# A change to a kernel

A Trainium2 kernel in Tile for eight cores. Each change is traced through the code before it is run; then its result is given, and at the end why.

## The inputs

From the reference program:

~~~python
kernel_name = 'mk_conv_seq_d2_conv_nchw384_ce5685'
~~~

The reference program's inputs, by name, type and shape, before any split over the cores:

~~~text
x: bfloat16 [4, 384, 48, 48]
L0_conv_conv_w: bfloat16 [384, 1, 7, 7]
L0_conv_bn_gamma: bfloat16 [384]
L0_conv_bn_beta: bfloat16 [384]
L0_conv_bn_mean: bfloat16 [384]
L0_conv_bn_var: bfloat16 [384]
L0_conv_ln_gamma: bfloat16 [384]
L0_conv_ln_beta: bfloat16 [384]
L0_conv_qkv_w: bfloat16 [1152, 384]
L0_conv_qkv_b: bfloat16 [1152]
L0_conv_proj_w: bfloat16 [384, 384]
L0_conv_proj_b: bfloat16 [384]
L1_conv_dw_w: bfloat16 [384, 1, 7, 7]
L1_conv_dw_b: bfloat16 [384]
L1_conv_ln_g: bfloat16 [384]
L1_conv_ln_b: bfloat16 [384]
L1_conv_w1: bfloat16 [384, 1536]
L1_conv_b1: bfloat16 [1536]
L1_conv_grn_g: bfloat16 [1536]
L1_conv_grn_b: bfloat16 [1536]
L1_conv_w2: bfloat16 [1536, 384]
L1_conv_b2: bfloat16 [384]
~~~

## The kernel

This version passes the check below.

~~~python
import ml_dtypes
import numpy as np
import concourse.bass as bass
import concourse.tile as tile
from concourse import mybir
from concourse.libnrt import PhysicalAddress, get_dma_mask_from_physical, logical_to_physical_core_id
from concourse.kernels.custom_comms.mesh import tile_mesh_allgather_device
F32 = mybir.dt.float32
BF = mybir.dt.bfloat16
I32 = mybir.dt.int32
AF = mybir.ActivationFunctionType
ALU = mybir.AluOpType
AX = mybir.AxisListType
ET = mybir.EngineType
GROUPS = [list(range(8))]
C, NT, NQ, HD, CH = 384, 2304, 1152, 48, 384
SCALE = HD ** -0.5
SAFE = 60.0
def input_shard_spec():
    return {"x": (("core_a", "core_b"), None, None, None)}
def _bf(a):
    return np.ascontiguousarray(np.asarray(a, dtype=np.float32).astype(ml_dtypes.bfloat16))
def _tables():
    ident = np.eye(128, dtype=np.float32)
    perm = np.zeros((128, 3, 512), np.float32)
    for c in range(C):
        h, d = divmod(c, HD)
        perm[c % 128, c // 128, h * 64 + d] = 1.0
    sel = np.zeros((128, 128), np.float32)
    sel[48, 0:64] = 1.0
    sel[112, 64:128] = 1.0
    m32 = np.zeros((128, 32), np.float32)
    for p in range(128):
        m32[p, p % 32] = 1.0
    blk = np.zeros((128, 32), np.float32)
    blk[0:48, 0::2] = 1.0
    blk[64:112, 1::2] = 1.0
    misc = np.concatenate([ident, sel, m32, blk], axis=1)
    edge = np.zeros((2, 128, 8), np.float32)
    for h in range(2):
        for p in range(128):
            s = p // 32
            for r in range(3):
                edge[h, p, r] = float(h) if r < 3 - s else 1.0
            for r in range(8, 12):
                edge[h, p, r - 5] = float(1 - h) if r >= 11 - s else 1.0
            edge[h, p, 7] = 1.0 if p in (48, 112) else 0.0
    pair = np.zeros((8, 128, 8), np.float32)
    for k in range(8):
        pair[k, :, k] = 1.0
        pair[k, :, k ^ 1] = 1.0
    return misc, perm, edge, pair
def kernel(tc, ins, outs):
    nc = tc.nc
    x = ins["x"]
    out = outs[0]
    misc_n, perm_n, edge_n, pair_n = _tables()
    misc_d = nc.inline_tensor(_bf(misc_n), name="misc_c")
    perm_d = nc.inline_tensor(_bf(perm_n), name="perm_c")
    edge_d = nc.inline_tensor(edge_n, name="edge_c")
    pair_d = nc.inline_tensor(pair_n, name="pair_c")
    zero_d = nc.inline_tensor(_bf(np.zeros((128, 3, 240))), name="zero_c")
    yland = [nc.dram_tensor(f"yland{i}", [8, C, CH], BF) for i in range(3)]
    x1d = nc.dram_tensor("x1d", [C, 32, 48], BF)
    pid = nc.partition_id()
    h = pid % 2
    partner = nc.s_assert_within(pid + 1 - 2 * h, 0, 7)
    def crow(j):
        return lin((2 - j) * 8, (2 * j - 2) * 8)
    def lin(a, b):
        return a + h * b if b > 0 else (a if b == 0 else (a + b) + (1 - h) * (-b))
    def gtok(j, dr):
        return lin((16 - 8 * j + dr) * 48, (8 + 16 * j) * 48)
    def ltok(j, dr):
        return lin((16 - 8 * j + dr) * 48, (16 * j - 16) * 48)
    with (
        tc.sbuf_pool(name="sb", bufs=1) as sb,
        tc.sbuf_pool(name="wk", bufs=2) as wk,
    ):
        cur = {}
        pro = tc.psum_pool(name="pp", bufs=7)
        cur["pool"], cur["bufs"] = pro.__enter__(), 7
        def psS():
            return cur["pool"].tile([128, 2, 512], F32, name="psS", bufs=2)
        def psO():
            return cur["pool"].tile([128, 2, 512], F32, name="psO", bufs=1)
        def psM(dt=F32, shape=(128, 512)):
            return cur["pool"].tile(list(shape), dt, name="psM", bufs=cur["bufs"])
        nc.scalar.preload_act_table_set("natural_log_exp_and_others")
        x_sb = sb.tile([128, 3, NQ], BF, name="x_sb")
        x_ot = sb.tile([128, 3, NQ], BF, name="x_ot", tag="x1")
        xr = x[0].rearrange("(t p) h w -> p t (h w)", p=128)
        xg = x[0].rearrange("(g c) h w -> c g (h w)", c=32)
        misc = sb.tile([128, 320], BF, name="misc")
        ident, sel, m32, blk = misc[:, 0:128], misc[:, 128:256], misc[:, 256:288], misc[:, 288:320]
        edge = sb.tile([128, 8], F32, name="edge")
        pairm = sb.tile([128, 8], F32, name="pairm")
        wqkp = sb.tile([128, 3, 3, 512], BF, name="wqkp", tag="tW")
        wqT, wkT, perm = wqkp[:, 0], wqkp[:, 1], wqkp[:, 2]
        qkvw = sb.tile([96, 12, C], BF, name="qkvw", tag="tB")
        pw = sb.tile([128, 3, C], BF, name="pw", tag="pw")
        EARLY = [("L0_conv_ln_gamma", 3), ("L0_conv_ln_beta", 3), ("L0_conv_bn_gamma", 3), ("L0_conv_bn_beta", 3),
                 ("L0_conv_bn_mean", 3), ("L0_conv_bn_var", 3), ("L0_conv_proj_b", 3)]
        LATE = [("L1_conv_dw_b", 3), ("L1_conv_ln_g", 3), ("L1_conv_ln_b", 3), ("L1_conv_b2", 3), ("L1_conv_b1", 12),
                ("L1_conv_grn_g", 12), ("L1_conv_grn_b", 12)]
        PCOL = {}
        n0 = 8
        for nm, k in EARLY:
            PCOL[nm] = n0
            n0 += k
        n1 = 0
        for nm, k in LATE:
            PCOL[nm] = 36 + n1
            n1 += k
        prow0 = sb.tile([n0, 128], BF, name="prow0")
        prow1 = sb.tile([n1, 128], BF, name="prow1")
        prm = sb.tile([128, 36 + n1], F32, name="prm")
        grnb = sb.tile([128, 12], BF, name="grnb")
        vbp = sb.tile([128, 4], BF, name="vbp")
        pb = sb.tile([128, 3], F32, name="pb")
        def load_row(eng, nm, k, t, r0):
            eng.dma_start(out=t[r0 : r0 + k, :], in_=ins[nm].rearrange("(t p) -> t p", p=128))
        nc.vector.memset(prow0[0:8, :], 0.0)
        v_sb = sb.tile([128, 18, 8, 64], BF, name="v_sb", tag="tV")
        pwT = sb.tile([128, 4, C], BF, name="pwT")
        ones = sb.tile([128, 128], BF, name="ones")
        nc.scalar.dma_start(out=misc[:], in_=misc_d[:, :])
        for j in range(3):
            nc.sync.dma_start(out=x_sb[:, :, j * CH : (j + 1) * CH], in_=xr[:, :, bass.ds(gtok(j, 0), CH)])
        def load_taps(w, name, eng):
            t = sb.tile([128, 12, 56], BF, name="taps", tag="taps")
            nc.vector.memset(t[:], 0.0)
            wf = w.rearrange("(g c) o kh kw -> c g (o kh kw)", c=32)
            for s in range(4):
                eng.dma_start(out=t[32 * s : 32 * s + 32, :, 0 : 49 - 7 * s], in_=wf[:, :, 7 * s : 49])
            return t
        taps0 = load_taps(ins["L0_conv_conv_w"], "taps0", nc.scalar)
        nc.scalar.dma_start(out=qkvw[:], in_=ins["L0_conv_qkv_w"].rearrange("(j o) c -> o j c", o=96))
        xsl = []
        def xs_tile():
            t = sb.tile([128, 12, 12, 48], BF, name="xs", tag="xs", bufs=2)
            return t
        def load_xs0(j, engs):
            t = xs_tile()
            for s in range(4):
                if not isinstance(engs, (list, tuple)):
                    engs = [engs] * 4
                eng = engs[s]
                dst = t[32 * s : 32 * s + 32].rearrange("c g h w -> c g (h w)")
                if j < 2:
                    eng.dma_start(out=dst, in_=xg[:, :, bass.ds(gtok(j, s - 3), 576)])
                else:
                    if s < 3:
                        eng.dma_start(out=dst[:, :, 0 : (3 - s) * 48], in_=xg[:, :, bass.ds(h * ((37 + s) * 48), (3 - s) * 48)])
                    eng.dma_start(out=dst[:, :, (3 - s) * 48 : (11 - s) * 48], in_=xg[:, :, bass.ds(h * (40 * 48), 384)])
                    eng.dma_start(out=dst[:, :, (11 - s) * 48 :], in_=xg[:, :, bass.ds(8 * 48 + h * (36 * 48), (s + 1) * 48)])
            return t
        nc.vector.memset(ones[:], 1.0)
        nc.vector.memset(wqkp[:, 0:2], 0.0)
        nc.vector.memset(v_sb[:], 0.0)
        nc.vector.memset(v_sb[:, :, :, 48:49], 1.0)
        nc.vector.memset(pwT[:], 0.0)
        xs00 = load_xs0(0, [nc.sync, nc.scalar, nc.sync, nc.scalar])
        nc.gpsimd.dma_start(out=x_ot[:], in_=xr[:, :, bass.ds((1 - h) * NQ, NQ)])
        nc.gpsimd.dma_start(out=perm, in_=perm_d[:, :, :])
        r0 = 8
        for nm, k in EARLY:
            load_row(nc.sync, nm, k, prow0, r0)
            r0 += k
        qb = ins["L0_conv_qkv_b"]
        for i in range(2):
            nc.sync.dma_start(
                out=prow0[4 * i : 4 * i + 4, :].rearrange("r (s z) -> r s z", s=2)[:, :, 0:48],
                in_=qb[768 * i : 768 * i + 384].rearrange("(r s d) -> r s d", s=2, d=48))
        nc.sync.dma_start(out=edge[:], in_=edge_d[bass.ds(h, 1), :, :].rearrange("a p f -> p (a f)"))
        xs01 = load_xs0(1, nc.sync)
        nc.sync.dma_start(out=pw[:], in_=ins["L0_conv_proj_w"].rearrange("(j o) c -> o j c", o=128))
        nc.sync.dma_start(out=pairm[:], in_=pair_d[bass.ds(pid, 1), :, :].rearrange("a p f -> p (a f)"))
        r0 = 0
        for nm, k in LATE:
            load_row(nc.sync, nm, k, prow1, r0)
            r0 += k
        taps1 = load_taps(ins["L1_conv_dw_w"], "taps1", nc.sync)
        x1v = x1d[:, :, :].rearrange("(t p) h w -> p t (h w)", p=128)
        x1g = x1d[:, :, :].rearrange("(g c) h w -> c g (h w)", c=32)
        nc.sync.dma_start(out=x1v[:, :, 0:144], in_=zero_d[:, :, 0:144])
        nc.sync.dma_start(out=x1v[:, :, 27 * 48 :], in_=zero_d[:, :, :])
        eps6 = sb.tile([128, 2], F32, name="eps6")
        nc.vector.memset(eps6[:, 0:1], 1e-6)
        nc.vector.memset(eps6[:, 1:2], 1e-5)
        def P(nm, j):
            return prm[:, PCOL[nm] + j : PCOL[nm] + j + 1]
        def diag_part(wd, taps, k, eng):
            src = taps[:].rearrange("p g (a k) -> p (g a) k", a=2)[:, :, 0:7]
            eng.tensor_tensor(
                wd[:, 6 * k : 6 * k + 6],
                src[:, 6 * k : 6 * k + 6].unsqueeze(3).to_broadcast([128, 6, 7, 32]),
                m32.unsqueeze(1).unsqueeze(1).to_broadcast([128, 6, 7, 32]),
                ALU.mult,
            )
        wd0 = sb.tile([128, 24, 7, 32], BF, name="wd0", tag="wd0")
        for k in range(4):
            diag_part(wd0, taps0, k, nc.vector)
        bn = sb.tile([128, 9], F32, name="bn")
        def params0():
            pt0 = psM(BF, (128, 128))
            nc.tensor.transpose(pt0[:, 0:n0], prow0[:], ident[0:n0, 0:n0])
            nc.vector.tensor_copy(prm[:, 0:n0], pt0[:, 0:n0])
            nc.vector.tensor_copy(vbp[:], prm[:, 4:8])
            c_g, c_b, c_m, c_v = (PCOL["L0_conv_bn_" + n] for n in ("gamma", "beta", "mean", "var"))
            nc.scalar.activation(bn[:, 6:9], prm[:, c_v : c_v + 3], AF.Ln, bias=eps6[:, 1:2])
            nc.scalar.activation(bn[:, 6:9], bn[:, 6:9], AF.Exp, scale=-0.5)
            nc.vector.tensor_mul(bn[:, 0:3], bn[:, 6:9], prm[:, c_g : c_g + 3])
            nc.vector.tensor_mul(bn[:, 6:9], bn[:, 0:3], prm[:, c_m : c_m + 3])
            nc.vector.tensor_sub(bn[:, 3:6], prm[:, c_b : c_b + 3], bn[:, 6:9])
        wvT = sb.tile([128, 3, C], BF, name="wvT")
        def wtrans():
            for t in range(3):
                for i, dst in enumerate((wkT, wqT, wvT)):
                    b0 = {0: 4, 1: 0, 2: 8}[i]
                    pt = psM(BF, (128, 4, 96))
                    for j in range(4):
                        nc.tensor.transpose(pt[:, j, :], qkvw[:, b0 + j, 128 * t : 128 * t + 128], ident[0:96, 0:96])
                    if i < 2:
                        o = dst[:, t, :].rearrange("p (h z) -> p h z", z=64)[:, :, 0:48]
                        nc.scalar.copy(o, pt[:].rearrange("p j (s d) -> p (j s) d", s=2))
                    else:
                        nc.scalar.copy(dst[:, t, :], pt[:].rearrange("p j o -> p (j o)"))
        def run(*micro):
            for m in micro:
                for _, f in m:
                    f()
        class LN:
            def __init__(self, src, dst, gname, bname, main):
                self.src, self.dst, self.g, self.b, self.main = src, dst, gname, bname, main
                self.n = CH
            def s1(self):
                def mm(t):
                    if t == 0:
                        self.mu_ps = psM()
                        if callable(self.src):
                            self.src = self.src()
                    nc.tensor.matmul(self.mu_ps[:, 0:CH], ones[:], self.src[:, t, :], start=(t == 0), stop=(t == 2))
                    if t == 2:
                        mu = wk.tile([128, CH], BF, name="mu")
                        if self.main:
                            nc.vector.tensor_scalar(mu[:], self.mu_ps[:, 0:CH], 1.0 / C, None, ALU.mult)
                        else:
                            nc.scalar.activation(mu[:], self.mu_ps[:, 0:CH], AF.Copy, scale=1.0 / C)
                        self.xc = wk.tile([128, 3, CH], BF, name="xc", bufs=3)
                        nc.vector.tensor_tensor(self.xc[:], self.src, mu[:].unsqueeze(1).to_broadcast([128, 3, CH]), ALU.subtract)
                        self.sq = wk.tile([128, 3, CH], BF, name="sq", bufs=2)
                        if self.main:
                            nc.vector.tensor_tensor(self.sq[:], self.xc[:], self.xc[:], ALU.mult)
                        else:
                            nc.scalar.activation(self.sq[:], self.xc[:], AF.Square)
                return [(200, lambda t=t: mm(t)) for t in range(3)]
            def s2(self):
                def mm(t):
                    if t == 0:
                        self.v_ps = psM()
                    nc.tensor.matmul(self.v_ps[:, 0:CH], ones[:], self.sq[:, t, :], start=(t == 0), stop=(t == 2))
                return [(200, lambda t=t: mm(t)) for t in range(3)]
            def s3(self):
                def f():
                    xc, dst = self.xc, self.dst
                    lnv = wk.tile([128, CH], F32, name="lnv", bufs=1)
                    nc.scalar.activation(lnv[:], self.v_ps[:, 0:CH], AF.Ln, bias=eps6[:, 0:1], scale=1.0 / C)
                    rstd = wk.tile([128, CH], BF, name="rstd")
                    nc.scalar.activation(rstd[:], lnv[:], AF.Exp, scale=-0.5)
                    nc.vector.tensor_tensor(xc[:], xc[:], rstd[:].unsqueeze(1).to_broadcast([128, 3, CH]), ALU.mult)
                    eng = nc.vector if self.main else nc.gpsimd
                    for t in range(3):
                        eng.tensor_scalar(dst[:, t, :], xc[:, t, :], P(self.g, t), P(self.b, t), ALU.mult, ALU.add)
                return [(0, f)]
        WAIT = [(200, None)]
        def ln_fill(l):
            return l.s1() + WAIT * 9 + l.s2() + WAIT * 5 + l.s3()
        ORDER = [(0, 3), (1, 3)] + [(a, d) for a in range(2) for d in (2, 4, 1, 5, 0, 6)]
        def conv_part(acc, xin, wd, t, idx):
            av = acc[:, 0:CH].rearrange("p (r w) -> p r w", w=48)
            for i in idx:
                a, d = ORDER[i]
                off = d - 3
                j0, j1 = max(0, -off), 48 - max(0, off)
                for g4 in range(4):
                    g = 4 * t + g4
                    nc.tensor.matmul(
                        av[32 * g4 : 32 * g4 + 32, :, j0:j1],
                        wd[:, 2 * g + a, d, :],
                        xin[:, g, 4 * a : 4 * a + 8, j0 + off : j1 + off],
                        start=(i == 0),
                        stop=(i == len(ORDER) - 1),
                        tile_position=(0, 32 * g4),
                        skip_group_check=True,
                    )
        WARM = 18
        xn = sb.tile([128, 3, NT], BF, name="xn", tag="tA")
        zn = sb.tile([128, 3, NQ], BF, name="zn", tag="tZ")
        q_sb = sb.tile([128, 4, NQ], BF, name="q_sb", tag="tQ")
        k_sb = sb.tile([128, 4, NT], BF, name="k_sb", tag="tK")
        attn = sb.tile([128, 4, NQ], BF, name="attn")
        def sl(c):
            return slice(c * CH, (c + 1) * CH)
        def conv(xin, wd, t, evac):
            box = {}
            def f(i):
                if i == 0:
                    box["acc"] = psM()
                conv_part(box["acc"], xin(), wd, t, (i,))
                if i == 13:
                    evac(box["acc"][:, 0:CH])
            return [(200, lambda i=i: f(i)) for i in range(14)]
        def conv0(xin, zc, t):
            return conv(xin, wd0, t, lambda acc: nc.vector.tensor_scalar(
                zc()[:, t, :], acc, bn[:, t : t + 1], bn[:, 3 + t : 4 + t], ALU.mult, ALU.add))
        def accum(mms, evac):
            box = {}
            def f(i):
                if i == 0:
                    box["acc"] = psM()
                a, b = mms[i]
                nc.tensor.matmul(box["acc"][:, 0:CH], a, b, start=(i == 0), stop=(i == len(mms) - 1))
                if i == len(mms) - 1:
                    evac(box["acc"][:, 0:CH])
            return [(200, lambda i=i: f(i)) for i in range(len(mms))]
        def kproj(r, c, act=False):
            def evac(acc):
                if act:
                    nc.scalar.activation(k_sb[:, r, sl(c)], acc, AF.Identity, bias=edge[:, 7:8])
                else:
                    nc.vector.tensor_scalar(k_sb[:, r, sl(c)], acc, edge[:, 7:8], None, ALU.add)
            return accum([(wkT[:, t, 128 * r : 128 * r + 128], xn[:, t, sl(c)]) for t in range(3)], evac)
        def qproj(r, q):
            ts = [t for t in range(3) if 96 * r < 128 * t + 128 and 96 * r + 96 > 128 * t]
            return accum(
                [(wqT[:, t, 128 * r : 128 * r + 128], xn[:, t, sl(q)]) for t in range(3)]
                + [(perm[:, t, 128 * r : 128 * r + 128], zn[:, t, sl(q)]) for t in ts],
                lambda acc: nc.vector.tensor_scalar(q_sb[:, r, sl(q)], acc, prm[:, r : r + 1], None, ALU.add))
        def vproj(kt):
            return accum(
                [(xn[:, t, 128 * kt : 128 * kt + 128], wvT[:, t, :]) for t in range(3)],
                lambda acc: nc.vector.tensor_copy(v_sb[:, kt, :, 0:48], acc.rearrange("p (h d) -> p h d", d=48)))
        lns = []
        for c in range(6):
            src = x_sb if c < 3 else x_ot
            lns.append(LN(src[:, :, sl(c % 3)], xn[:, :, sl(c)], "L0_conv_ln_gamma", "L0_conv_ln_beta", False))
        NV = 4
        zc0 = wk.tile([128, 3, CH], BF, name="zc")
        lz = LN(zc0[:], zn[:, :, sl(0)], "L0_conv_ln_gamma", "L0_conv_ln_beta", False)
        cv = [conv0(lambda: xs00, lambda: zc0, t) for t in range(3)]
        L = lns
        def kp(c):
            return kproj(0, c, act=True)
        def vp(*ks):
            for k in ks:
                run(vproj(k))
        with tc.manual_schedule(engines={ET.PE}):
            warm = psM()
            for i in range(WARM):
                nc.tensor.matmul(warm[:, 0:512], ones[:], wqkp[:, 0, 0, :], start=True, stop=True)
            wtrans()
            run(L[0].s1(), L[1].s1(), L[0].s2(), L[2].s1())
            params0()
            run(L[0].s3(), L[1].s2(), L[1].s3(), L[2].s2(), L[2].s3(), kp(0), kp(1), cv[0], kp(2), L[3].s1(), cv[1], L[3].s2(), L[3].s3())
            run(L[4].s1(), cv[2], L[4].s2(), L[4].s3(), L[5].s1(), lz.s1(), kp(3), L[5].s2(), kp(4), lz.s2(), lz.s3(), L[5].s3())
            vp(*range(NV))
            run(kp(5), qproj(0, 0))
        w1 = sb.tile([128, 3, 1536], BF, name="w1", tag="tB")
        nc.sync.dma_start(out=w1[:], in_=ins["L1_conv_w1"].rearrange("(t p) f -> p t f", p=128))
        pt1 = psM(BF, (128, 128))
        nc.tensor.transpose(pt1[:, 0:n1], prow1[:], ident[0:n1, 0:n1])
        nc.vector.tensor_copy(prm[:, 36 : 36 + n1], pt1[:, 0:n1])
        nc.vector.tensor_copy(grnb[:], prm[:, PCOL["L1_conv_grn_b"] : PCOL["L1_conv_grn_b"] + 12])
        wd1 = sb.tile([128, 24, 7, 32], BF, name="wd1")
        def pw_tr(r):
            box = {}
            def f(j):
                if j == 0:
                    box["pt"] = psM(BF, (128, 3, 128))
                pt = box["pt"]
                for s in range(2):
                    c0 = 96 * r + 48 * s
                    nc.tensor.transpose(pt[64 * s : 64 * s + 48, j, :], pw[:, j, c0 : c0 + 48], ident)
                if j == 2:
                    for s in range(2):
                        nc.vector.tensor_copy(pwT[64 * s : 64 * s + 48, r, :], pt[64 * s : 64 * s + 48].rearrange("p j o -> p (j o)"))
            return [(200, lambda j=j: f(j)) for j in range(3)]
        def pbias():
            def f():
                acc = psM()
                for t in range(3):
                    for r in range(4):
                        nc.tensor.matmul(acc[:, t : t + 1], pwT[:, r, 128 * t : 128 * t + 128], vbp[:, r : r + 1], start=(r == 0), stop=(r == 3))
                c0 = PCOL["L0_conv_proj_b"]
                nc.vector.tensor_tensor(pb[:], acc[:, 0:3], prm[:, c0 : c0 + 3], ALU.add)
            return [(600, f)]
        x1 = sb.tile([128, 3, NQ], BF, name="x1", tag="x1")
        def proj(q, t):
            return accum(
                [(pwT[:, r, 128 * t : 128 * t + 128], attn[:, r, sl(q)]) for r in range(4)],
                lambda acc: nc.vector.scalar_tensor_tensor(
                    x1[:, t, sl(q)], acc, pb[:, t : t + 1], x_sb[:, t, sl(q)], ALU.add, ALU.add))
        pro.__exit__(None, None, None)
        main = tc.psum_pool(name="ps", bufs=1, reuse_waits="tile")
        cur["pool"], cur["bufs"] = main.__enter__(), 2
        LAG = 2
        NOW = 10 ** 6
        BATCH = 600
        def attention(units, fillers, rate):
            steps = [(q, r, kt) for (q, r) in units for kt in range(18)]
            flat = [(dl, c, f) for dl, m in fillers for c, f in m]
            for k in range(len(flat) - 2, -1, -1):
                flat[k] = (min(flat[k][0], flat[k + 1][0]),) + flat[k][1:]
            pend, late = {}, []
            budget, fi, n, av, last, i = 0.0, 0, len(steps), 0, -9, 0
            O = None
            while True:
                if i < n:
                    q, r, kt = steps[i]
                    S = psS()
                    for par in range(2):
                        b = 64 * par
                        for c in range(2):
                            k0 = 128 * kt + 64 * c
                            nc.tensor.matmul(
                                S[64 * c : 64 * c + 64, par, 0:CH],
                                k_sb[b : b + 64, r, k0 : k0 + 64],
                                q_sb[b : b + 64, r, sl(q)],
                                start=True, stop=True, tile_position=(b, 64 * c),
                            )
                    pt = wk.tile([128, 2, CH], BF, name="pt", bufs=6)
                    nc.scalar.activation(pt[:], S[:, :, 0:CH], AF.Exp, scale=SCALE)
                    pend[i] = pt
                done = 0
                while av < n and av <= i - LAG and done < 2:
                    q, r, kt = steps[av]
                    if kt == 0 and i < last + 3:
                        break
                    if kt == 0:
                        O = psO()
                    pt = pend.pop(av)
                    for half in range(2):
                        for par in range(2):
                            nc.tensor.matmul(
                                O[64 * par : 64 * par + 64, half, 0:CH],
                                v_sb[64 * half : 64 * half + 64, kt, 2 * r + par, :],
                                pt[64 * half : 64 * half + 64, par, :],
                                start=(kt == 0), stop=(kt == 17), tile_position=(64 * half, 64 * par),
                            )
                    if kt == 17:
                        last = i
                        o0 = wk.tile([128, CH], F32, name="o0", bufs=1)
                        nc.vector.tensor_copy(o0[:], O[:, 0, 0:CH])
                        ou = wk.tile([128, CH], BF, name="ou")
                        nc.vector.tensor_tensor(ou[:], o0[:], O[:, 1, 0:CH], ALU.add)
                        def norm(q=q, r=r, ou=ou):
                            bc = psM()
                            nc.tensor.matmul(bc[:, 0:CH], sel, ou[:], start=True, stop=True)
                            rec = wk.tile([128, CH], F32, name="rec", bufs=1)
                            nc.vector.reciprocal(rec[:], bc[:, 0:CH])
                            nc.vector.tensor_tensor(attn[:, r, sl(q)], ou[:], rec[:], ALU.mult)
                        late.append((i + 3, norm))
                    av += 1
                    done += 1
                while late and late[0][0] <= i:
                    late.pop(0)[1]()
                budget += rate
                forced = fi < len(flat) and flat[fi][0] <= i
                if budget >= BATCH or forced:
                    while fi < len(flat) and (flat[fi][0] <= i or budget >= flat[fi][1] > 0 or flat[fi][1] == 0):
                        _, c, f = flat[fi]
                        budget -= c
                        if f is not None:
                            f()
                        fi += 1
                    budget = max(budget, -600.0)
                i += 1
                if av == n and not late and fi == len(flat):
                    break
        bx = {}
        def do(f):
            return (NOW, [(0, f)])
        def mask_slot2(t):
            for i, rr in enumerate((0, 1, 2, 8, 9, 10, 11)):
                nc.gpsimd.tensor_scalar(t[:, :, rr, :], t[:, :, rr, :], edge[:, i : i + 1], None, ALU.mult)
        def start_slot2():
            bx["xs2"] = load_xs0(2, nc.sync)
        def zc_new(k):
            bx["zc%d" % k] = wk.tile([128, 3, CH], BF, name="zc")
        kmx = sb.tile([128, 9], F32, name="kmx")
        bsq = {}
        def bound_sq(i):
            def f():
                t = wk.tile([128, 4, CH], BF, name="bsq", bufs=1)
                src = k_sb[:, :, sl(i)] if i < 6 else q_sb[:, :, sl(i - 6)]
                nc.gpsimd.tensor_tensor(t[:], src, src, ALU.mult)
                bsq[i] = t
            return do(f)
        def bound(i):
            def f():
                acc = psM()
                for r in range(4):
                    nc.tensor.matmul(acc[32 * r : 32 * r + 32, 0:CH], blk, bsq[i][:, r], start=True, stop=True, tile_position=(0, 32 * r))
                nc.vector.reduce_max(kmx[:, i : i + 1], acc[:, 0:CH], axis=AX.X)
            return (NOW, [(200, f)])
        fill = []
        for kt in range(NV, 18):
            fill.append((kt, vproj(kt)))
        for r in range(1, 4):
            for c in range(6):
                fill.append((18 * r + 3 * c - 3, kproj(r, c)))
                if c == 0:
                    fill.append((18 * r - 3, qproj(r, 0)))
        fill.append(do(lambda: zc_new(1)))
        for t in range(3):
            fill.append((NOW, conv0(lambda: xs01, lambda: bx["zc1"], t)))
        l1 = LN(lambda: bx["zc1"][:], zn[:, :, sl(1)], "L0_conv_ln_gamma", "L0_conv_ln_beta", True)
        fill += [do(start_slot2), bound_sq(0), (NOW, l1.s1() + WAIT)]
        for r in range(4):
            fill.append((NOW, pw_tr(r)))
        fill.append((NOW, l1.s2() + WAIT))
        fill.append((NOW, pbias() + WAIT * 3 + l1.s3()))
        fill += [bound(0), bound_sq(1), (NOW, WAIT * 10)]
        for r in range(4):
            fill.append((72 + 18 * r - 3, qproj(r, 1)))
        fill += [bound(1), do(lambda: mask_slot2(bx["xs2"])), bound_sq(2), do(lambda: zc_new(2))]
        for t in range(3):
            m = conv0(lambda: bx["xs2"], lambda: bx["zc2"], t)
            fill.append((NOW, m[0:7]))
            fill.append(do(lambda t=t: diag_part(wd1, taps1, t, nc.gpsimd)))
            fill.append((NOW, m[7:14]))
            fill += [bound(2 + t), bound_sq(3 + t)]
        l2 = LN(lambda: bx["zc2"][:], zn[:, :, sl(2)], "L0_conv_ln_gamma", "L0_conv_ln_beta", True)
        fill += [(NOW, l2.s1() + WAIT * 6), bound(5), bound_sq(6), (NOW, l2.s2() + WAIT * 5 + l2.s3()),
                 do(lambda: diag_part(wd1, taps1, 3, nc.gpsimd)), (NOW, WAIT * 6)]
        for r in range(4):
            fill.append((NOW if r else 144 - 3, qproj(r, 2)))
        fill += [bound(6), bound_sq(7), (NOW, WAIT * 12), bound(7), bound_sq(8), (NOW, WAIT * 14), bound(8)]
        bad_i = sb.tile([1, 1], I32, name="bad_i")
        def verdict():
            mm = wk.tile([128, 4], F32, name="mm")
            nc.vector.reduce_max(mm[:, 0:1], kmx[:, 0:6], axis=AX.X)
            nc.vector.reduce_max(mm[:, 1:2], kmx[:, 6:9], axis=AX.X)
            nc.vector.tensor_tensor(mm[:, 2:3], mm[:, 0:1], mm[:, 1:2], ALU.mult)
            ind = wk.tile([128, 1], BF, name="ind")
            nc.vector.tensor_scalar(ind[:], mm[:, 2:3], float((SAFE / SCALE) ** 2), None, ALU.is_lt)
            acc = psM()
            nc.tensor.matmul(acc[0:1, 0:1], ind[:], ones[:, 0:1], start=True, stop=True)
            nc.vector.tensor_scalar(bad_i[:], acc[0:1, 0:1], -1.0, 128.0, ALU.mult, ALU.add)
        fill.append((NOW, [(300, verdict)]))
        UNITS = [(q, r) for q in range(3) for r in range(4)]
        FIRST = 9
        with tc.manual_schedule(engines={ET.PE, ET.Activation, ET.Pool}):
            attention(UNITS[:FIRST], fill, 380.0)
        bad = nc.values_load(bad_i[0:1, 0:1], min_val=0, max_val=128)
        with tc.If(bad > 0):
            for r in range(4):
                for qt in range(9):
                    qs = slice(qt * 128, qt * 128 + 128)
                    mc = wk.tile([128, 128], BF, name="mc")
                    nc.vector.memset(mc[:], 0.0)
                    for s in range(2):
                        b = 64 * s
                        mx = wk.tile([128, 8], F32, name="mx")
                        for c in range(6):
                            acc = psM()
                            nc.tensor.matmul(acc[:, 0:CH], q_sb[b : b + 64, r, qs], k_sb[b : b + 64, r, sl(c)], start=True, stop=True, tile_position=(b, 0))
                            nc.vector.reduce_max(mx[:, c : c + 1], acc[:, 0:CH], axis=AX.X)
                        nc.vector.reduce_max(mx[:, 6:7], mx[:, 0:6], axis=AX.X)
                        nc.vector.tensor_scalar(mc[:, 48 + b : 49 + b], mx[:, 6:7], -1.0, None, ALU.mult)
                    acc = psM()
                    nc.tensor.matmul(acc[:, 0:128], mc[:], ident, start=True, stop=True)
                    nc.vector.tensor_tensor(q_sb[:, r, qs], q_sb[:, r, qs], acc[:, 0:128], ALU.add)
            attention(UNITS[:FIRST], [], 0.0)
        ss = sb.tile([128, 3, 12], F32, name="ss")
        yn = sb.tile([128, 3, NQ], BF, name="yn", tag="tZ")
        def x1_store(q):
            nc.sync.dma_start(out=x1v[:, :, bass.ds(ltok(q, 3), CH)], in_=x1[:, :, sl(q)])
        def load_xs1(q):
            t = xs_tile()
            for s in range(4):
                nc.sync.dma_start(out=t[32 * s : 32 * s + 32].rearrange("c g h w -> c g (h w)"),
                                  in_=x1g[:, :, bass.ds(ltok(q, s), 576)])
            return t
        bnd = sb.tile([128, 2, 3, 144], BF, name="bnd", tag="pw")
        evh = sb.tile([128, 8, 864], BF, name="evh", tag="tA")
        xs1 = {}
        def halo():
            nc.gpsimd.tensor_copy(bnd[:, 0], x1[:, :, 0:144])
            nc.gpsimd.tensor_copy(bnd[:, 1], x1[:, :, 240:384])
            tile_mesh_allgather_device(tc, evh[:], bnd[:].rearrange("p a b c -> p (a b c)"), "R p f -> S p R f", replica_groups=GROUPS)
            ev = evh[:].rearrange("p r (e x) -> p (r e) x", e=2)
            nc.sync.dma_start(out=x1v[:, :, bass.ds(lin(27 * 48, -27 * 48), 144)],
                              in_=ev[:, bass.ds(partner * 2 + h, 1), :].rearrange("p e (t n) -> p (e t) n", t=3))
        zb = {}
        def zc_get(q):
            if q not in zb:
                zb[q] = wk.tile([128, 3, CH], BF, name="zc")
            return zb[q]
        def conv1(q, t):
            return conv(lambda: xs1[q], wd1, t, lambda acc: nc.vector.tensor_scalar(
                zc_get(q)[:, t, :], acc, P("L1_conv_dw_b", t), None, ALU.add))
        fill = []
        for q in (0, 1):
            for t in range(3):
                fill.append((3 + 3 * q + t, proj(q, t)))
            fill.append((8, [(0, lambda q=q: x1_store(q))]))
            if q == 0:
                fill.append((8, [(0, halo)]))
        fill.append((9, [(0, lambda: xs1.update({0: load_xs1(0)}))]))
        fill.append((NOW, WAIT * 80))
        for t in range(3):
            fill.append((NOW, conv1(0, t)))
        lb = LN(lambda: zc_get(0)[:], yn[:, :, sl(0)], "L1_conv_ln_g", "L1_conv_ln_b", True)
        fill.append((NOW, ln_fill(lb)))
        w2 = sb.tile([128, 12, C], BF, name="w2", tag="tW")
        nc.sync.dma_start(out=w2[:], in_=ins["L1_conv_w2"].rearrange("(t p) f -> p t f", p=128))
        with tc.manual_schedule(engines={ET.PE, ET.Activation}):
            attention(UNITS[FIRST:], fill, 500.0)
        for t in range(3):
            run(proj(2, t))
        x1_store(2)
        hha = sb.tile([128, 6, NQ], BF, name="hha", tag="tK")
        hhb = sb.tile([128, 6, NQ], BF, name="hhb", tag="tV")
        H = lambda f, s: (hha if f < 6 else hhb)[:, f % 6, s]
        junk = sb.tile([128, CH], BF, name="junk")
        for q in (1, 2):
            xs1[q] = load_xs1(q)
            for t in range(3):
                run(conv1(q, t))
            l = LN(zc_get(q)[:], yn[:, :, sl(q)], "L1_conv_ln_g", "L1_conv_ln_b", True)
            run(l.s1(), l.s2(), l.s3())
        for q in range(3):
            s = sl(q)
            for f in range(12):
                acc = psM()
                for t in range(3):
                    nc.tensor.matmul(acc[:, 0:CH], w1[:, t, 128 * f : 128 * f + 128], yn[:, t, s], start=(t == 0), stop=(t == 2))
                nc.scalar.activation(H(f, s), acc[:, 0:CH], AF.Gelu, bias=P("L1_conv_b1", f))
                nc.vector.scalar_tensor_tensor(
                    junk[:], H(f, s), 1.0, H(f, s), ALU.mult, ALU.mult, accum_out=ss[:, q, f : f + 1])
        gs = sb.tile([128, 12], F32, name="gs")
        nc.vector.tensor_tensor(gs[:], ss[:, 0], ss[:, 1], ALU.add)
        nc.vector.tensor_tensor(gs[:], gs[:], ss[:, 2], ALU.add)
        evg = sb.tile([128, 8, 12], F32, name="evg")
        tile_mesh_allgather_device(tc, evg[:], gs[:], "R p f -> S p R f", replica_groups=GROUPS)
        gt = sb.tile([128, 8, 12], F32, name="gt")
        nc.vector.tensor_tensor(gt[:], evg[:], pairm[:].unsqueeze(2).to_broadcast([128, 8, 12]), ALU.mult)
        gx = sb.tile([128, 12], F32, name="gx")
        nc.vector.reduce_sum(gx[:], gt[:].rearrange("p r f -> p f r"), axis=AX.X)
        nc.scalar.activation(gx[:], gx[:], AF.Sqrt)
        onef = sb.tile([128, 128], F32, name="onef")
        nc.vector.memset(onef[:], 1.0)
        gm_ps = psM()
        nc.tensor.matmul(gm_ps[:, 0:12], onef[:], gx[:], start=True, stop=True)
        gm = sb.tile([128, 1], F32, name="gm")
        nc.vector.reduce_sum(gm[:], gm_ps[:, 0:12], axis=AX.X)
        nc.vector.tensor_scalar(gm[:], gm[:], 1.0 / 1536, 1e-6, ALU.mult, ALU.add)
        nc.vector.reciprocal(gm[:], gm[:])
        cg = PCOL["L1_conv_grn_g"]
        mul = sb.tile([128, 12], F32, name="mul")
        nc.vector.scalar_tensor_tensor(mul[:], gx[:], gm[:], prm[:, cg : cg + 12], ALU.mult, ALU.mult)
        nc.vector.tensor_scalar(mul[:], mul[:], 1.0, None, ALU.add)
        w2s = sb.tile([128, 12, C], BF, name="w2s", tag="wd0")
        for f in range(12):
            nc.vector.tensor_scalar(w2s[:, f, :], w2[:, f, :], mul[:, f : f + 1], None, ALU.mult)
        b2 = sb.tile([128, 3], F32, name="b2")
        for t in range(3):
            acc = psM()
            for f in range(12):
                nc.tensor.matmul(acc[:, 0:1], w2[:, f, 128 * t : 128 * t + 128], grnb[:, f : f + 1], start=(f == 0), stop=(f == 11))
            nc.vector.tensor_tensor(b2[:, t : t + 1], acc[:, 0:1], P("L1_conv_b2", t), ALU.add)
        ypc = []
        y = sb.tile([128, 3, 3, CH], BF, name="y", tag="tQ")
        for q in range(3):
            s = sl(q)
            yt = y[:, q]
            for t in range(3):
                acc = psM()
                for f in range(12):
                    nc.tensor.matmul(acc[:, 0:CH], w2s[:, f, 128 * t : 128 * t + 128], H(f, s), start=(f == 0), stop=(f == 11))
                nc.vector.scalar_tensor_tensor(
                    yt[:, t, :], acc[:, 0:CH], b2[:, t : t + 1], x1[:, t, s], ALU.add, ALU.add)
            ypc.append(yt)
        lv = [yl[:, :, :].rearrange("r (t p) n -> r p t n", p=128) for yl in yland]
        ob = out[:, :, :, :].rearrange("b c (e h) w -> b e c (h w)", e=2)
        with tc.collective(replica_groups=GROUPS, shared_outs=[yl[:, :, :] for yl in yland], sems=3) as cc:
            for arm in tc.SwitchCoreId([ET.Pool], n=128):
                me = arm.logical % 8
                base = arm.logical - me
                def phys(r):
                    return logical_to_physical_core_id(base + r, arm.node_id_4, trn_type="TRN2")
                if me:
                    dst = PhysicalAddress.from_phys(phys(0), node_id=arm.node_id_4)
                    mask = get_dma_mask_from_physical(arm.pa.phys, phys(0))
                    for q in range(3):
                        cc.remote_dma(lv[q][me], ypc[q], remote_sem=cc.sems[q], pid=dst.pnc, routing_id=dst.rid, dma_engine_mask=mask)
                else:
                    cc.wait_entry_barrier(synchronizes=[yl[:, :, :] for yl in yland])
                    total = sum(get_dma_mask_from_physical(phys(r), phys(0)).bit_count() for r in range(1, 8))
                    for q in range(3):
                        nc.gpsimd.dma_start(out=lv[q][0], in_=ypc[q])
                        cc.wait_inc(cc.sems[q], total, acquire=[yland[q][:, :, :]])
                        for e in range(2):
                            c0 = (16 - 8 * q + e * (16 * q - 16)) * 48
                            nc.gpsimd.dma_start(
                                out=ob[:, e, :, c0 : c0 + CH],
                                in_=yland[q][:, :, :].rearrange("(b e) c n -> e b c n", e=2)[e])
        main.__exit__(None, None, None)
~~~

## The check

Each version is built for the chip and then run in the instruction-level simulator with its race detector on. The run must end, and the outputs must be finite and agree with the reference within bounds. A version can fail by a data race, a semaphore race, a deadlock, NaN or inf, wrong values, a read of memory that it has not written, or a refusal by the build. The simulator fills memory that was never written with NaN and refuses most reads of bytes that still belong to an earlier tile. Tile gives a tile its slot at its first write; tiles of one tag take their slots in the order in which the code first writes them, while other ready work may be reordered; a deadlock over slots is found when the kernel is built. The race detector takes semaphore waits and drains, with what follows from them, as order. Queue order serves between TensorE's matmuls and transposes, except in the row-tile case below; on another engine it does not order a compute instruction's write after an earlier compute instruction's read, whatever the distance. It also counts as data races, when nothing orders them, two engines on one PSUM bank and 32-partition quadrant, reads included; two matmuls from different row tiles of one tiling mode into one bank and quadrant; and two Pool instructions in which different Q7 cores both read or both write the same 16 partitions, the cores being counted from each operand's start partition. A wait on an engine's compute instruction covers its earlier compute instructions. Most reads of SBUF or PSUM bytes last written under another tensor's name are refused, padding included.

## Change 1, to the kernel above

~~~diff
--- before.py
+++ after.py
@@ -273,9 +273,13 @@
                     for t in range(3):
                         eng.tensor_scalar(dst[:, t, :], xc[:, t, :], P(self.g, t), P(self.b, t), ALU.mult, ALU.add)
                 return [(0, f)]
-        WAIT = [(200, None)]
+        WAIT = [(0, None)]
+        def mark(k):
+            return [(0, k)]
+        def after(k, n):
+            return [(0, (k, n))]
         def ln_fill(l):
-            return l.s1() + WAIT * 9 + l.s2() + WAIT * 5 + l.s3()
+            return l.s1() + mark("a") + after("a", 9) + l.s2() + mark("b") + after("b", 4) + l.s3()
         ORDER = [(0, 3), (1, 3)] + [(a, d) for a in range(2) for d in (2, 4, 1, 5, 0, 6)]
         def conv_part(acc, xin, wd, t, idx):
             av = acc[:, 0:CH].rearrange("p (r w) -> p r w", w=48)
@@ -409,9 +413,20 @@
         BATCH = 600
         def attention(units, fillers, rate):
             steps = [(q, r, kt) for (q, r) in units for kt in range(18)]
-            flat = [(dl, c, f) for dl, m in fillers for c, f in m]
+            nst = len(steps)
+            flat = [(min(dl, nst - 4), c, f) for dl, m in fillers for c, f in m]
             for k in range(len(flat) - 2, -1, -1):
                 flat[k] = (min(flat[k][0], flat[k + 1][0]),) + flat[k][1:]
+            cum = [0.0]
+            for _, c, _f in flat:
+                cum.append(cum[-1] + c)
+            marks = {}
+            def needed(i):
+                best = 0.0
+                for k in range(fi, len(flat)):
+                    if k + 1 == len(flat) or flat[k + 1][0] != flat[k][0]:
+                        best = max(best, (cum[k + 1] - cum[fi]) / max(1, flat[k][0] - i))
+                return best
             pend, late = {}, []
             budget, fi, n, av, last, i = 0.0, 0, len(steps), 0, -9, 0
             O = None
@@ -465,16 +480,23 @@
                     done += 1
                 while late and late[0][0] <= i:
                     late.pop(0)[1]()
-                budget += rate
-                forced = fi < len(flat) and flat[fi][0] <= i
-                if budget >= BATCH or forced:
-                    while fi < len(flat) and (flat[fi][0] <= i or budget >= flat[fi][1] > 0 or flat[fi][1] == 0):
-                        _, c, f = flat[fi]
-                        budget -= c
-                        if f is not None:
-                            f()
+                budget += max(rate, needed(i))
+                if budget >= BATCH or i >= n or (fi < len(flat) and flat[fi][0] <= i):
+                    while fi < len(flat):
+                        dl, c, f = flat[fi]
+                        if isinstance(f, tuple):
+                            if i < marks.get(f[0], -99) + f[1] and i < n and dl > i:
+                                break
+                        else:
+                            if budget < c and i < n and dl > i:
+                                break
+                            budget -= c
+                            if isinstance(f, str):
+                                marks[f] = i
+                            elif f is not None:
+                                f()
                         fi += 1
-                    budget = max(budget, -600.0)
+                    budget = max(min(budget, 300.0), -600.0)
                 i += 1
                 if av == n and not late and fi == len(flat):
                     break
@@ -505,38 +527,67 @@
                 nc.vector.reduce_max(kmx[:, i : i + 1], acc[:, 0:CH], axis=AX.X)
             return (NOW, [(200, f)])
         fill = []
+        A = lambda m: fill.append((NOW, m))
         for kt in range(NV, 18):
             fill.append((kt, vproj(kt)))
+        A(mark("k"))
+        fill.append(do(lambda: zc_new(1)))
+        kq = [[kproj(r, c) for c in range(6)] for r in range(4)]
         for r in range(1, 4):
             for c in range(6):
-                fill.append((18 * r + 3 * c - 3, kproj(r, c)))
+                fill.append((18 * r + 3 * c - 3, kq[r][c]))
                 if c == 0:
                     fill.append((18 * r - 3, qproj(r, 0)))
-        fill.append(do(lambda: zc_new(1)))
-        for t in range(3):
-            fill.append((NOW, conv0(lambda: xs01, lambda: bx["zc1"], t)))
+            if r < 3:
+                A(conv0(lambda: xs01, lambda: bx["zc1"], r - 1))
+            if r == 3:
+                A(conv0(lambda: xs01, lambda: bx["zc1"], 2))
         l1 = LN(lambda: bx["zc1"][:], zn[:, :, sl(1)], "L0_conv_ln_gamma", "L0_conv_ln_beta", True)
-        fill += [do(start_slot2), bound_sq(0), (NOW, l1.s1() + WAIT)]
+        fill += [do(start_slot2), bound_sq(0)]
+        A(l1.s1() + mark("l"))
         for r in range(4):
-            fill.append((NOW, pw_tr(r)))
-        fill.append((NOW, l1.s2() + WAIT))
-        fill.append((NOW, pbias() + WAIT * 3 + l1.s3()))
-        fill += [bound(0), bound_sq(1), (NOW, WAIT * 10)]
-        for r in range(4):
-            fill.append((72 + 18 * r - 3, qproj(r, 1)))
-        fill += [bound(1), do(lambda: mask_slot2(bx["xs2"])), bound_sq(2), do(lambda: zc_new(2))]
-        for t in range(3):
-            m = conv0(lambda: bx["xs2"], lambda: bx["zc2"], t)
-            fill.append((NOW, m[0:7]))
-            fill.append(do(lambda t=t: diag_part(wd1, taps1, t, nc.gpsimd)))
-            fill.append((NOW, m[7:14]))
-            fill += [bound(2 + t), bound_sq(3 + t)]
+            A(pw_tr(r))
+        A(after("l", 8) + l1.s2() + mark("m"))
+        A(pbias())
+        A(after("m", 4) + l1.s3() + mark("n"))
+        fill += [bound(0), bound_sq(1), do(lambda: mask_slot2(bx["xs2"])), do(lambda: zc_new(2))]
+        m0 = [conv0(lambda: bx["xs2"], lambda: bx["zc2"], t) for t in range(3)]
+        A(after("n", 6))
+        fill.append((72 - 2, qproj(0, 1)))
+        A(bound(1)[1])
+        fill.append(bound_sq(2))
+        A(m0[0])
+        fill.append(do(lambda: diag_part(wd1, taps1, 0, nc.gpsimd)))
+        fill.append((90 - 2, qproj(1, 1)))
+        A(bound(2)[1])
+        fill.append(bound_sq(3))
+        A(m0[1])
+        fill.append(do(lambda: diag_part(wd1, taps1, 1, nc.gpsimd)))
+        A(bound(3)[1])
+        fill.append(bound_sq(4))
+        fill.append((108 - 2, qproj(2, 1)))
+        A(m0[2])
         l2 = LN(lambda: bx["zc2"][:], zn[:, :, sl(2)], "L0_conv_ln_gamma", "L0_conv_ln_beta", True)
-        fill += [(NOW, l2.s1() + WAIT * 6), bound(5), bound_sq(6), (NOW, l2.s2() + WAIT * 5 + l2.s3()),
-                 do(lambda: diag_part(wd1, taps1, 3, nc.gpsimd)), (NOW, WAIT * 6)]
-        for r in range(4):
-            fill.append((NOW if r else 144 - 3, qproj(r, 2)))
-        fill += [bound(6), bound_sq(7), (NOW, WAIT * 12), bound(7), bound_sq(8), (NOW, WAIT * 14), bound(8)]
+        A(mark("c") + after("c", 3) + l2.s1() + mark("d"))
+        A(bound(4)[1])
+        fill.append(bound_sq(5))
+        fill.append((126 - 2, qproj(3, 1)))
+        A(after("d", 8) + l2.s2() + mark("e"))
+        A(bound(5)[1])
+        A(after("e", 4) + l2.s3() + mark("f"))
+        fill.append(do(lambda: diag_part(wd1, taps1, 2, nc.gpsimd)))
+        fill.append(do(lambda: diag_part(wd1, taps1, 3, nc.gpsimd)))
+        A(after("f", 6))
+        fill.append((138, qproj(0, 2)))
+        for r in range(1, 4):
+            A(qproj(r, 2))
+        fill += [bound_sq(6)]
+        A(mark("g") + after("g", 7))
+        fill += [bound(6), bound_sq(7)]
+        A(mark("g2") + after("g2", 7))
+        fill += [bound(7), bound_sq(8)]
+        A(mark("g3") + after("g3", 7))
+        A(bound(8)[1])
         bad_i = sb.tile([1, 1], I32, name="bad_i")
         def verdict():
             mm = wk.tile([128, 4], F32, name="mm")
@@ -552,7 +603,7 @@
         UNITS = [(q, r) for q in range(3) for r in range(4)]
         FIRST = 9
         with tc.manual_schedule(engines={ET.PE, ET.Activation, ET.Pool}):
-            attention(UNITS[:FIRST], fill, 380.0)
+            attention(UNITS[:FIRST], fill, 330.0)
         bad = nc.values_load(bad_i[0:1, 0:1], min_val=0, max_val=128)
         with tc.If(bad > 0):
             for r in range(4):
@@ -609,7 +660,8 @@
             if q == 0:
                 fill.append((8, [(0, halo)]))
         fill.append((9, [(0, lambda: xs1.update({0: load_xs1(0)}))]))
-        fill.append((NOW, WAIT * 80))
+        fill.append((9, mark("h")))
+        fill.append((NOW, after("h", 24)))
         for t in range(3):
             fill.append((NOW, conv1(0, t)))
         lb = LN(lambda: zc_get(0)[:], yn[:, :, sl(0)], "L1_conv_ln_g", "L1_conv_ln_b", True)
@@ -617,7 +669,7 @@
         w2 = sb.tile([128, 12, C], BF, name="w2", tag="tW")
         nc.sync.dma_start(out=w2[:], in_=ins["L1_conv_w2"].rearrange("(t p) f -> p t f", p=128))
         with tc.manual_schedule(engines={ET.PE, ET.Activation}):
-            attention(UNITS[FIRST:], fill, 500.0)
+            attention(UNITS[FIRST:], fill, 300.0)
         for t in range(3):
             run(proj(2, t))
         x1_store(2)
~~~

### Trace

1. Hunks in order.
   - `WAIT` becomes zero-cost. `mark` puts a string and `after` puts a tuple in the function place, and `ln_fill` uses them. No memory is touched.
   - `attention` head: deadlines are capped at `nst - 4`; `cum`, `marks` and `needed` are added.
   - `attention` drain loop: new break rules, and budget capped to the range -600 to 300.
   - First filler list: reordered. It touches the order of users of psM (2 slots), `bsq` (1 slot), `zc` (2), `xs` (2), and the Pool order of `mask_slot2`, `bound_sq` and `diag_part`.
   - Rates: 380 to 330, and 500 to 300.
   - Second filler list: 80 waits become `mark("h")` and `after("h", 24)`.

2. Python validity of the new loop. `needed` closes over `fi`, which is assigned below its definition but before its first call, `budget += max(rate, needed(i))`. For `attention(UNITS[:FIRST], [], 0.0)`, `flat` is empty, so `cum` is `[0.0]`, the range in `needed` is empty and `best` is 0.0. `A(bound(1)[1])` takes the micro list out of `(NOW, [(200, f)])`. Strings and tuples are never called, because both are tested before `f()`. `A` closes over `fill`; it is not called after `fill` is rebound for the second list.

3. Does the drain loop terminate, and can it stall for ever? Every deadline is at most `nst - 4`: 158 for 162 steps, 50 for 54. At i = 158 each break needs `dl > i`, which is false, so the rest drains. While stalled at an `after`, the budget is cut to 300; the next step gives 300+330 = 630, or 300+300 = 600, both at least 600, so the loop is entered again. The costliest micro, `pbias` at 600, costs no more than `BATCH`. The exit condition `fi == len(flat)` is reached.

4. Are operands of S written in time? S of step i is issued at the head of iteration i, and fillers with deadline d run by the end of iteration d.
   - First trip: `kproj(1,0)` and `qproj(1,0)` have deadline 15, needed at 18. `kproj(1,1)` has 18, needed at 21.
   - Middle: `qproj(0,1)` has 70, needed at 72; then 88 for 90, 106 for 108 and 124 for 126.
   - Last: `qproj(0,2)` has 138, needed at 144. `qproj(1..3, 2)` are capped to 158 and serve the second attention.
   - `vproj(kt)` has deadline kt; its AV runs no earlier than iteration kt+2.
   
   The backward minimum keeps list order, so nothing is overtaken.

5. Are operands of the fillers produced earlier in the list? `qproj(r,1)` reads `zn` chunk 1, written by `l1.s3`, which stands before `qproj(0,1)`. `qproj(r,2)` reads chunk 2, written by `l2.s3`, which stands before `(138, qproj(0, 2))`. `l1` reads `bx["zc1"]`; its three convs stand at r = 1, 2, 3, all before `A(l1.s1() + mark("l"))`. `zc_new(2)` precedes the `m0` trips. `m0` reads `xs2` after `mask_slot2`, and `start_slot2` stands before both. These closures look `bx` up when they run, so building `m0` early reads nothing.

6. Do the bound squares stay ordered with a single `bsq` slot? The list reads sq0, b0, sq1, b1, sq2, b2, sq3, b3, sq4, b4, sq5, b5, sq6, b6, sq7, b7, sq8, b8. Each square's write follows the matmuls that read the previous tile, so a slot wait points only backwards on PE. `bound_sq(0)` reads all four r of `k_sb`, and all `kq` trips for r = 1..3 precede it. `bound_sq(7)` reads query chunk 1 after `qproj(3,1)`, and `bound_sq(8)` reads chunk 2 after `qproj(r,2)`. Columns 0 to 8 of `kmx` are all written before `verdict`.

7. Can Pool and PE wait on each other? Pool order is sq1, mask, sq2, diag 0, sq3, and so on. The mask waits for the `xs2` DMA, which needs the `xs00` slot; its readers `cv` ran before the main attention. PE reaches b1 needing only sq1, ahead of the mask. b2 needs sq2, which needs the mask and b1, both earlier. No backward edge appears. All these Pool operands start at partition 0, so each Q7 core keeps its own 16 partitions.

8. PSUM slots: does any `psM` tile stay open while two more are wanted? `conv` and `accum` groups are whole in the list, so only `norm` comes between, making two. The harder place is `l2.s2`, `bound(5)`, `after("e", 4)`, `l2.s3`: `v_ps` stays open until its Ln while `bound(5)` and perhaps a `norm` take tiles. Likewise `l1.s2`, `pbias`, then `l1.s3`. Each `bound` or `pbias` tile is freed by its DVE read (`reduce_max`, `tensor_tensor` into `pb`), which does not depend on s3. Slots come from a free pool, so a following `norm` can take that freed slot while `v_ps` keeps its own. The earlier list had `pbias` between `l1.s2` and `l1.s3` as well. Were slots handed out in strict rotation, `norm` could wait on an Ln issued later; this remains the main doubt.

9. PSUM banks: psS 2×2, psO 2 and psM 2 give 8 banks, unchanged. The tile positions of `bound` and `attention` are unchanged, so no new pair of row tiles meets in one bank. Moved matmuls into a recycled psM tile follow its release by the DVE reader.

10. LN buffers. `l1` and `l2` never overlap: `l1.s3` stands before `m0`. So `lnv` (1), `sq` (2), `xc` (3) and `mu` (2) fit. The third `zc` tile needs `zc0`, whose reader `lz` is finished.

11. `wd1` parts 0..3 are all emitted in the first list; `conv1(0)` reads them in the second. Moving part 2 later keeps it ahead.

12. Second list: `halo` (8), the stores (8) and the `xs1` load (9) keep their order. `conv1(0, t)` follows `after("h", 24)`, or is forced at 50. If the load is late, PE merely waits; the tile dependency orders it. `evh` on tag `tA` follows the last `xn` reader, `qproj(3,2)`, in the first list. `ln_fill` holds `v_ps` plus at most one `norm` tile: two slots.

13. Weighing: the change alters issue order and pacing only. Every moved reader still follows its writer. The riskiest new access is `bound(5)` between `l2.s2` and `l2.s3` with two psM slots, closed by the `reduce_max` that frees its tile independently. The forecast is that the version passes; a build-time slot deadlock is the leading alternative.

Verdict before the run: it passes the check (chance of passing: 83 in 100).

### Result

The version passed the check.

## Why change 1 passed

A near version read memory that it had not written, or went out of bounds:

~~~text
concourse.bass_interp.WorkerFailure: Worker process crashed during simulation: 1 (exit code 1), 2 (exit code 1), 3 (exit code 1), 4 (exit code 1), 5 (exit code 1), 6 (exit code 1), 7 (exit code 1), 8 (exit code 1)
Worker 1 raised RuntimeError: Attempt to read data for sbuf tensor q_sb_219 (id: 33) accessed memory that's uninitialized
(The other workers' errors are in this exception's `raised`, and on stderr.)
~~~

From that version to this one:

~~~diff
--- before.py
+++ after.py
@@ -482,12 +482,12 @@
                     late.pop(0)[1]()
                 budget += max(rate, needed(i))
-                if budget >= BATCH or i >= n:
+                if budget >= BATCH or i >= n or (fi < len(flat) and flat[fi][0] <= i):
                     while fi < len(flat):
-                        _, c, f = flat[fi]
+                        dl, c, f = flat[fi]
                         if isinstance(f, tuple):
-                            if i < marks.get(f[0], -99) + f[1] and i < n:
+                            if i < marks.get(f[0], -99) + f[1] and i < n and dl > i:
                                 break
                         else:
-                            if budget < c and i < n:
+                            if budget < c and i < n and dl > i:
                                 break
                             budget -= c
@@ -497,5 +497,5 @@
                                 f()
                         fi += 1
-                    budget = min(budget, 300.0)
+                    budget = max(min(budget, 300.0), -600.0)
                 i += 1
                 if av == n and not late and fi == len(flat):
~~~

The place most likely to break is a projection paced too late. S of step i reads `q_sb[b : b + 64, r, sl(q)]` at the head of its iteration, so the `qproj` filler for that (r, q) must already have been issued. A tile dependency can order a read only behind a write that the code has already traced.

`needed(i)` raises the rate but guarantees nothing. A filler list can sit below `BATCH`, or an `after` can hold everything behind it. One example is `after("n", 6)` in front of `qproj(0, 1)`, which has deadline 70 for use at step 72.

What guarantees it is the entry test `(fi < len(flat) and flat[fi][0] <= i)` together with `dl > i` in both breaks. An overdue filler, and everything listed before it under the backward minimum, is issued by the end of iteration dl. The kernel before the change had the same protection in `forced` and `flat[fi][0] <= i`.

The near version had neither clause, and nothing overrode a hold or a budget break before `i >= n`. Its run stopped on `q_sb_219 ... uninitialized`: an S matmul read a q block whose projection had not been issued. The message does not name the block; one behind an `after` hold is likely. The deciding rule comes from the code and the message: the simulator refuses a matmul's read of bytes never written, and issue order here is set by the Python loop.

On a chip. No chip run of this version is shown, and a pass in the simulator leaves that open.

The trace in hindsight. The forecast was right. Step 4 decided it: deadlines 15 for use at 18, 70 for 72, and 138 for 144, all enforced through the entry test and the `dl > i` test named in step 3. Step 3 is false in part: "the budget is cut to 300; the next step gives 300+330 = 630". `min(budget, 300.0)` is a ceiling, so a budget of 100 gives 430, below 600, and re-entry takes another step unless `needed` or a deadline brings it sooner; termination still holds. Step 8 left open how the two `psM` slots are handed out, a point of builder behaviour; the pass settles that no slot deadlock arises here. Step 9 is false in one detail, "its release by the DVE reader": a `v_ps` tile is read by the Ln in `nc.scalar.activation(lnv[:], self.v_ps[:, 0:CH], AF.Ln, ...)`, so ScalarE frees it; the order still holds. Step 13 called the `bound(5)` PSUM use the riskiest access, whereas the near run shows the forced deadlines carried the risk.

To carry over. When a change adds pacing or hold markers to a list of fillers that feed a main loop, check that an overdue filler overrides every hold and budget break before the step that reads its output.
